# A change to a kernel

A Trainium2 kernel in raw Bass. Each change is traced through the code before it is run; then its result is given, and at the end why.

## The inputs

From the reference program:

~~~python
kernel_name = 'mk_adj_resnorm_d2_adj_r2_a75b9e'
~~~

The reference program's inputs, by name, type and shape:

~~~text
x: float32 [2048, 512]
adj: float32 [2048, 2048]
L0_gnn_W: float32 [8, 512, 64]
L0_gnn_a1: float32 [8, 64]
L0_gnn_a2: float32 [8, 64]
L0_gnn_W1: float32 [256, 512]
L0_gnn_b1: float32 [256]
L0_gnn_W2: float32 [128, 256]
L0_gnn_b2: float32 [128]
L0_gnn_W3: float32 [256, 128]
L0_gnn_b3: float32 [256]
L0_gnn_W4: float32 [512, 256]
L0_gnn_b4: float32 [512]
L1_gnn_rel_pair_index: int32 [10000, 2]
L1_gnn_Wq: float32 [512, 512]
L1_gnn_bq: float32 [512]
L1_gnn_Wk: float32 [512, 512]
L1_gnn_bk: float32 [512]
~~~

## The kernel

This version passes the check below. Parts that the changes do not touch are left out, as marked.

~~~python
import concourse.bass as bass
from concourse import mybir
from contextlib import ExitStack
F32 = mybir.dt.float32
BF16 = mybir.dt.bfloat16
I32 = mybir.dt.int32
ALU = mybir.AluOpType
ACT = mybir.ActivationFunctionType
AX = mybir.AxisListType
P = 128
N, F, H, DH = 2048, 512, 8, 64
NT = N // P
KT = F // P
BLK = 512
NB = N // BLK
TI = BLK // P
E1, E2, E3 = 256, 128, 256
EDGES = 10000
ET = 80
EP = EDGES // ET
TRASH = N * N
CH = 8
SPAN = 78.0
LOW = -44.0
EPS = 1e-5
DIAG = 1e-7
NP_BUF = 4
RING = 4
def build(nc, a):
    ds = bass.ds
    with ExitStack() as ctx:
        def sb(name, shape, dt=F32):
            return ctx.enter_context(nc.sbuf_tensor(name, shape, dt))
        def sem(name):
            return ctx.enter_context(nc.semaphore(name))
        def dram(name, shape, dt=F32):
            return nc.dram_tensor(name, shape, dt).ap()
# ... lines 38 to 45 left out
        U = sb("U", [P, NT, H, DH])
        xs = U[:, :, :, :].rearrange("p j h d -> p j (h d)")
        WT = sb("WT", [P, 52, P])
        arena = sb("arena", [P, 15872])
        ED = sb("ED", [P, NT, H])
# ... lines 51 to 55 left out
        e_col = sb("e_col", [P, NT, 2 * H])
        Wa = sb("Wa", [P, KT, 2 * H])
        bcol = sb("bcol", [P, 5])
        zero = sb("zero", [P, 144])
        ident = sb("ident", [P, P])
# ... lines 61 to 82 left out
        x_in = [arena[:, 6144 + 512 * u:6656 + 512 * u] for u in range(2)]
# ... lines 84 to 87 left out
        s_row = arena[0:H, 8704:10752]
        d_row = arena[0:H, 10752:12800]
        d_lim = sb("d_lim", [H, 4])
        d_diag = sb("d_diag", [H, H])
        f_row = arena[0:ET, 12800:12928]
        pair_rows = adjT[:, 0:10, :].rearrange("p a n -> p (a n)").bitcast(F32)
        raw = U[:, :, :, :].rearrange("p j h d -> p (j h d)")
        w_raw = raw[:, 0:6656]
        W1r = w_raw[:, 0:1024].rearrange("p (o n) -> p o n", o=2)
        W2r = w_raw[:, 1024:1280]
        W3r = w_raw[:, 1280:1536].rearrange("p (o n) -> p o n", o=2)
        W4r = w_raw[:, 1536:2560].rearrange("p (o n) -> p o n", o=4)
        Wqr = w_raw[:, 2560:4608].rearrange("p (o n) -> p o n", o=4)
        Wkr = w_raw[:, 4608:6656].rearrange("p (o n) -> p o n", o=4)
        chunks = ([(W1r[:, o, k * P:(k + 1) * P]) for k in range(4) for o in range(2)]
                  + [W2r[:, k * P:(k + 1) * P] for k in range(2)]
                  + [W3r[:, o, :] for o in range(2)]
# ... lines 105 to 107 left out
        W1T = [WT[:, 2 * k:2 * k + 2, :].rearrange("p o n -> p (o n)") for k in range(4)]
        W2T = [WT[:, 8 + k, :] for k in range(2)]
# ... lines 110 to 120 left out
        z1T = arena[:, 8704:12800].rearrange("p (o n) -> p o n", o=2)
        z2T = arena[:, 12800:14848]
# ... lines 123 to 149 left out
        Z = tab[:, 464:592]
# ... lines 151 to 160 left out
        A = [arena[:, 512 * u:512 * u + 512] for u in range(4)]
# ... lines 162 to 164 left out
        ps = ctx.enter_context(nc.psum_tensor("ps", [P, 8, 512], F32))
        psb = ps[:, :, :].rearrange("p b n -> p (b n)").bitcast(BF16).rearrange("p (b n) -> p b n", b=8)
        consts = sem("consts")
        pairs_in = sem("pairs_in")
        w_in = sem("w_in")
        wh_in = sem("wh_in")
        small_in = sem("small_in")
        b4_in_s = sem("b4_in_s")
        bqk_in = sem("bqk_in")
# ... lines 174 to 183 left out
        wt_sb = sem("wt_sb")
        x_in_s = [sem(f"x_in_s{u}") for u in range(2)]
# ... lines 186 to 195 left out
        r_arg = sem("r_arg")
        r_ready = sem("r_ready")
        ed_ready = sem("ed_ready")
        u_ready = sem("u_ready")
# ... lines 200 to 207 left out
        P_ready = sem("P_ready")
# ... lines 209 to 211 left out
        den_ready = sem("den_ready")
        rden_ready = sem("rden_ready")
        att_ev = sem("att_ev")
# ... lines 215 to 219 left out
        z2_ps, z2_sb = sem("z2_ps"), sem("z2_sb")
# ... lines 221 to 272 left out
                   + [(adj_sb, 3), (adj_dg, 1), (att_ev, 1), (z1_sb, 4), (qk_sb, 2), (x1T_sb, 2), (x1_kept, 2), (P_free, NP_BUF), (A_ready, 4), (A_free, 4), (o_ev, 8)]
                   + [(s, 16) for s in qk_dma + out_dma])
        CHUNKS = ET // CH
        block = ctx.enter_context(nc.Block())
        @block.sync
        def _(sp):
            sp.wait_ge(consts, 1)
# ... lines 280 to 282 left out
                             a["W"][:, k * P:(k + 1) * P, :].rearrange("h p d -> p h d")).then_inc(wh_in, 16)
            for u, name in enumerate(("a1", "a2")):
                sp.dma_start(a_in[u], a[name].rearrange("h d -> (h d)").partition_broadcast(P)).then_inc(wh_in, 16)
            sp.dma_start(W1r, a["W1"].rearrange("(o p) n -> p o n", p=P)).then_inc(w_in, 16)
            sp.dma_start(W2r, a["W2"]).then_inc(w_in, 16)
            sp.dma_start(W3r, a["W3"].rearrange("(o p) n -> p o n", p=P)).then_inc(w_in, 16)
            sp.dma_start(W4r, a["W4"].rearrange("(o p) n -> p o n", p=P)).then_inc(w_in, 16)
            sp.dma_start(Wqr, a["Wq"].rearrange("(o p) n -> p o n", p=P)).then_inc(w_in, 16)
            sp.dma_start(Wkr, a["Wk"].rearrange("(o p) n -> p o n", p=P)).then_inc(w_in, 16)
            for u in range(2):
                sp.dma_start(x_in[u], a["x"][u * P:(u + 1) * P, :]).then_inc(x_in_s[u], 16)
            for c, name, n in ((0, "b1", 2), (2, "b2", 1), (3, "b3", 2)):
                for o in range(n):
                    sp.dma_start(bcol[:, c + o:c + o + 1],
                                 a[name][o * P:(o + 1) * P].unsqueeze(1)).then_inc(small_in, 16)
            sp.dma_start(b4_row[:, :], a["b4"].partition_broadcast(P)).then_inc(b4_in_s, 16)
            for w, name in enumerate(("bq", "bk")):
# ... lines 300 to 303 left out
            sp.dma_start(f_dram, f_row).then_inc(f_out, 16)
            sp.wait_ge(f_out, 16)
            sp.dma_start(pair_rows, f_dram.rearrange("t e -> (t e)").partition_broadcast(P)).then_inc(f_in, 16)
            def load_x(i, u):
                sp.wait_ge(xT_ps, i + (u - 1))
                sp.dma_start(x_in[u], a["x"][ds((i + u) * P, P), :]).then_inc(x_in_s[u], 16)
            def load_adj(i, u):
                sp.wait_ge(adj_cast, i + (u - 1))
                sp.dma_start(adj_raw[u], a["adj"][ds((i + u) * P, P), :]).then_inc(adj_in[u], 16)
# ... lines 313 to 319 left out
            with sp.Fori(NT // 4, NT // 2) as i_:
                for u in range(2):
                    load_adj(i_ * 2, u)
            sp.wait_ge(r_ready, 1)
            r_view = r_dram.rearrange("(g b u) n -> g u b n", b=NB, u=2)
            for h in range(H):
                sp.dma_start(r_view[h // 2, h % 2].unsqueeze(0),
                             s_row[h:h + 1, :].rearrange("p (b n) -> p b n", b=NB)).then_inc(r_out, 16)
            sp.wait_ge(r_out, 16 * H)
            for u in range(2):
                sp.dma_start(r_b[u], r_dram[u, :].partition_broadcast(P)).then_inc(r_in[u], 16)
            for k in range(4):
                sp.dma_start(d_dram[(60 + k) * P * BLK:(61 + k) * P * BLK, :].rearrange("(p m n) o -> p m (n o)", m=4, n=P),
                             zero[:, 0:P].unsqueeze(1).broadcast_to([P, 4, P])).then_inc(zeroed, 16)
            with sp.Fori(0, (NB * H - 2) // 2) as g_:
                g = g_ * 2
                for u in range(2):
                    sp.wait_ge(P_ready, (g + (u + 1)) * NT)
                    sp.dma_start(r_b[u], r_dram[ds(g + (u + 2), 1), :].rearrange("o n -> (o n)").partition_broadcast(P)
                                 ).then_inc(r_in[u], 16)
                for k in range(4):
                    sp.dma_start(d_dram[ds((g * 2 + k) * (P * BLK), P * BLK), :].rearrange("(p m n) o -> p m (n o)", m=4, n=P),
                                 zero[:, 0:P].unsqueeze(1).broadcast_to([P, 4, P])).then_inc(zeroed, 16)
            sp.wait_ge(us_ready, 2 * H)
            sp.dma_start(xs, a["x"].rearrange("(t p) n -> p t n", p=P)).then_inc(x_res_in, 16)
# ... lines 345 to 364 left out
        def _(pool):
            nc.gpsimd.memset(pairs[:, :], 0).then_inc(consts, 1)
            nc.gpsimd.memset(zero[:, :], 0.0).then_inc(consts, 1)
            nc.gpsimd.memset(ones[:, :], 1.0).then_inc(consts, 1)
            nc.gpsimd.memset(cst[:, 0:1], EPS).then_inc(consts, 1)
            nc.gpsimd.memset(cst[:, 1:2], LOW).then_inc(consts, 1)
            nc.gpsimd.memset(cst[:, 2:3], DIAG).then_inc(consts, 1)
            nc.gpsimd.memset(ident[:, :], 0.0).then_inc(consts, 1)
            nc.gpsimd.memset(tri, 1.0).then_inc(consts, 1)
            pool.wait_ge(consts, 8)
            nc.gpsimd.affine_select(ident[:, :], ident[:, :], [[-1, P]], ALU.not_equal, 1.0,
                                    base=0, channel_multiplier=1).then_inc(consts, 1)
            nc.gpsimd.affine_select(tri, tri, [[-1, P]], ALU.is_gt, 0.0,
                                    base=0, channel_multiplier=1).then_inc(consts, 1)
            nc.gpsimd.iota(biota[:, :], [[1, P]], 0, 0, allow_small_or_imprecise_dtypes=True).then_inc(consts, 1)
            nc.gpsimd.iota(eid[:, :], [[1, ET]], 0, ET).then_inc(consts, 1)
            pool.wait_ge(consts, 12)
            nc.gpsimd.tensor_copy(identb[:, :], ident[:, :]).then_inc(consts, 1)
            for s, n in credits:
                pool.sem_inc(s, n)
            pool.wait_ge(idx_ready, 1)
            pool.wait_ge(consts, 13)
            for t in range(ET):
                if t:
                    pool.wait_ge(t_out, 16 * t)
                nc.gpsimd.indirect_dma_start(
                    out=t_dram, out_offset=bass.IndirectOffsetOnAxis(ap=tidx[:, t:t + 1], axis=0),
                    in_=eid[:, t:t + 1], in_offset=None).then_inc(t_out, 16)
            pool.wait_ge(t_out, 16 * ET)
            adj_flat = a["adj"].rearrange("i (j o) -> (i j) o", o=1)
            for t in range(ET):
                nc.gpsimd.indirect_dma_start(
                    out=t_got[:, t:t + 1], out_offset=None, in_=t_dram,
                    in_offset=bass.IndirectOffsetOnAxis(ap=tidx[:, t:t + 1], axis=0)).then_inc(t_in, 16)
                nc.gpsimd.indirect_dma_start(
                    out=adj_got[:, t:t + 1], out_offset=None, in_=adj_flat,
                    in_offset=bass.IndirectOffsetOnAxis(ap=fn_i[:, t:t + 1], axis=0)).then_inc(aj_in, 16)
            for w in range(2):
                pool.wait_ge(qk_dma[w], 16 * (NT + 1))
            pool.wait_ge(x1_kept, NT + 2)
            pool.wait_ge(sq_done, 2 * NT)
            for t in range(ET):
                if t >= RING:
                    pool.wait_ge(rows_used, t - RING + 1)
                nc.gpsimd.indirect_dma_start(
                    out=k_rows[t % RING], out_offset=None, in_=k_dram,
                    in_offset=bass.IndirectOffsetOnAxis(ap=obj_i[:, t:t + 1], axis=0)).then_inc(k_in[t % RING], 16)
                nc.gpsimd.indirect_dma_start(
                    out=q_rows[t % RING], out_offset=None, in_=q_dram,
                    in_offset=bass.IndirectOffsetOnAxis(ap=sub_i[:, t:t + 1], axis=0)).then_inc(q_in[t % RING], 16)
            pool.wait_ge(didx_ready, 1)
            pool.wait_ge(zeroed, 16 * 64)
            for t in range(ET):
                if t % CH == 0:
                    pool.wait_ge(v_ready, 2 + t // CH + 1)
                nc.gpsimd.indirect_dma_start(
                    out=d_dram, out_offset=bass.IndirectOffsetOnAxis(ap=didx[:, t:t + 1], axis=0),
                    in_=v_e[:, t:t + 1], in_offset=None).then_inc(d_out, 16)
        @block.tensor
        def _(pe):
            mm, tr = nc.tensor.matmul, nc.tensor.transpose
            pe.wait_ge(consts, 13)
            pe.wait_ge(fn_ready, 1)
            tr(ps[0:ET, 7, 0:P], fn_f, ident[:, :]).then_inc(fn_ps, 1)
            pe.wait_ge(w_in, 16 * 6)
            for g in range(13):
                pe.wait_ge(wt_sb, g + 1)
                for k in range(4):
                    last = tr(ps[:, g % 2, k * P:(k + 1) * P], chunks[4 * g + k], ident[:, :])
# ... lines 434 to 437 left out
            def x_transposed(i):
                for u in range(2):
                    pe.wait_ge(x_in_s[u], i * 8 + 16)
                    pe.wait_ge(xT_sb, i + (u + 1))
                    for k in range(KT):
                        last = tr(ps[:, 2 + u, k * P:(k + 1) * P], x_in[u][:, k * P:(k + 1) * P], ident[:, :])
                    last.then_inc(xT_ps, 1)
            def x_products(i):
                for u in range(2):
                    pe.wait_ge(xT_sb, i + (u + 3))
                    pe.wait_ge(wh_sb, i + (u + 1))
                    pe.wait_ge(e_sb, i + (u + 1))
                    for k in range(KT):
                        mm(ps[:, 4 + u, :], xT[u][:, k * P:(k + 1) * P], W_in[:, k, :], start=(k == 0), stop=(k == KT - 1))
                    for k in range(KT):
                        last = mm(ps[:, 6 + u, 0:2 * H], xT[u][:, k * P:(k + 1) * P], Wa[:, k, :],
                                  start=(k == 0), stop=(k == KT - 1))
                    last.then_inc(wh_ps, 1)
            def adj_transposed(i, u):
                pe.wait_ge(adj_cast, i + (u + 1))
                for half in range(2):
                    pe.wait_ge(adj_sb, (i + u) * 2 + (half + 2))
                    for k in range(8):
                        j = half * 8 + k
                        last = tr(psb[:, half, k * P:(k + 1) * P], adj_b[u][:, j * P:(j + 1) * P], identb[:, :])
                    last.then_inc(adj_ps, 1)
            with pe.Fori(0, NT // 4) as i_:
                x_transposed(i_ * 2)
                x_products(i_ * 2)
            pe.wait_ge(wt_sb, 2 + 13)
            with pe.Fori(0, NT // 4) as i_:
                x_transposed(i_ * 2 + NT // 2)
                adj_transposed(i_ * 2, 0)
# ... lines 471 to 481 left out
                last.then_inc(rows_ps, 1)
            pe.wait_ge(d_ready, 1)
            mm(ps[:, 6, 0:H], ones[:, :], d_diag[:, :], start=True, stop=True).then_inc(d_ps, 1)
            with pe.Fori(NT // 4, NT // 2) as i_:
                for u in range(2):
                    adj_transposed(i_ * 2, u)
            pe.wait_ge(rows_sb, 8)
            for k in range(8):
                last = mm(ps[:, 2 + k // 4, (k % 4) * P:(k % 4 + 1) * P], ones[:, :], ones[:, :], start=True, stop=True)
            last.then_inc(bank_set, 1)
            with pe.Fori(0, H // 2) as hp:
                with pe.Fori(0, NB // 2) as b2:
                    for v in range(2):
                        m = hp * NB + b2 * 2 + v
                        pe.wait_ge(att_ev, m * 2 + 1)
                        for u in range(2):
                            pe.wait_ge(us_ready, hp * 4 + (2 * u + 2))
                            for j in range(NT):
                                pe.wait_ge(P_ready, m * (2 * NT) + (u * NT + j + 1))
                                mm(ps[:, 2 * v + u, :], Us[u][:, j, :], Pw[j % NP_BUF], start=(j == 0),
                                   stop=(j == NT - 1)).then_inc(P_free, 1)
            pe.wait_ge(wt_sb, 2 + 13)
            with pe.Fori(0, NB // 2) as b2:
                for v in range(2):
                    b = b2 * 2 + v
                    pe.wait_ge(enc_ready, b * 4 + 6)
                    for o in range(2):
                        pe.wait_ge(z1_sb, b * 2 + (o + 1))
                        for k in range(KT):
                            last = mm(ps[:, 2 + 2 * v + o, :], W1T[k][:, o * P:(o + 1) * P],
                                      encT[:, k, ds(b * BLK, BLK)], start=(k == 0), stop=(k == KT - 1))
                        last.then_inc(z1_ps, 1)
            for b in range(NB):
                pe.wait_ge(z1_sb, 4 + 2 * b + 2)
                for k in range(2):
                    last = mm(ps[:, 6 + b % 2, :], W2T[k], z1T[:, k, b * BLK:(b + 1) * BLK], start=(k == 0), stop=(k == 1))
                last.then_inc(z2_ps, 1)
                if b >= 1:
                    pe.wait_ge(z2_sb, b)
            pe.wait_ge(z1_sb, 4 + 2 * NB)
            for b in range(NB):
                pe.wait_ge(z2_sb, b + 1)
                if b == 0:
                    pe.wait_ge(z2_sb, NB)
                if b >= 2:
                    pe.wait_ge(z3_sb, 2 * (b - 1))
# ... lines 528 to 540 left out
            def x1_transposed(t, u):
                pe.wait_ge(x1_ready, t + 1)
                pe.wait_ge(x1T_sb, t + 1)
                for k in range(KT):
                    last = tr(ps[:, 2 + u, k * P:(k + 1) * P], y[u][:, k * P:(k + 1) * P], ident[:, :])
                last.then_inc(x1T_ps, 1)
            def q_and_k(t, u, more=True):
                pe.wait_ge(x1T_sb, t + 3)
                for w, wT in enumerate((WqT, WkT)):
                    pe.wait_ge(qk_sb, t * 2 + (w + 1))
                    for k in range(KT):
                        last = mm(ps[:, 4 + w, :], x1T[u][:, k * P:(k + 1) * P], wT[k],
                                  start=(k == 0), stop=(k == KT - 1))
                    last.then_inc(qk_ps, 1)
                    if w == 0 and more:
                        x1_transposed(t + 1, 1 - u)
# ... lines 557 to 598 left out
            pe.wait_ge(c_ready, 1)
            tr(ps[0:NT, 0, 0:P], c_col, ident[:, :]).then_inc(c_ps, 1)
            pe.wait_ge(t9_ready, 1)
            pe.wait_ge(mg_sb, 2 + CHUNKS)
# ... lines 603 to 626 left out
        def _(act):
            fn = nc.scalar.activation
            act.wait_ge(fn_ps, 1)
            nc.scalar.copy(f_row, ps[0:ET, 7, 0:P]).then_inc(f_row_ready, 1)
            for g in range(13):
                act.wait_ge(wt_ps, g + 1)
                nc.scalar.copy(WT[:, 4 * g:4 * g + 4, :].rearrange("p t n -> p (t n)"), ps[:, g % 2, :]).then_inc(wt_sb, 1)
            def x_copies(i):
                for u in range(2):
                    act.wait_ge(xT_ps, i + (u + 1))
                    act.wait_ge(wh_ps, i + (u + 1))
                    nc.scalar.copy(xT[u], ps[:, 2 + u, :]).then_inc(xT_sb, 1)
            def wh_copies(i):
                for u in range(2):
                    act.wait_ge(wh_ps, i + (u + 3))
                    nc.scalar.copy(U[:, ds(i + u, 1), :, :].rearrange("p o h d -> p (o h d)"),
                                   ps[:, 4 + u, :]).then_inc(wh_sb, 1)
                    nc.scalar.copy(e_col[:, ds(i + u, 1), :], ps[:, 6 + u, 0:2 * H]).then_inc(e_sb, 1)
            def adj_cast_and_sum(i, u):
                act.wait_ge(adj_in[u], i * 8 + 16)
                act.wait_ge(adj_sb, (i + u) * 2 + 1)
                fn(adj_b[u], adj_raw[u], ACT.Copy, accum_out=adj_sum[:, ds(i + u, 1)]).then_inc(adj_cast, 1)
            with act.Fori(0, NT // 4) as i_:
                x_copies(i_ * 2)
# ... lines 651 to 656 left out
            for g in range(4):
                act.wait_ge(rows_ps, g + 1)
                nc.scalar.copy(s_row[:, g * BLK:(g + 1) * BLK], ps[0:H, 2 + 2 * (g % 2), :]).then_inc(rows_sb, 1)
                nc.scalar.copy(d_row[:, g * BLK:(g + 1) * BLK], ps[0:H, 3 + 2 * (g % 2), :]).then_inc(rows_sb, 1)
            with act.Fori(NT // 4, 3 * NT // 8) as i_:
                for u in range(2):
                    adj_cast_and_sum(i_ * 2, u)
            act.wait_ge(r_arg, 1)
            fn(s_row, s_row, ACT.Exp, scale=0.8).then_inc(r_ready, 1)
            act.wait_ge(shift_ready, 1)
            fn(q_col[:, :, :], e_col[:, :, H:2 * H], ACT.Exp, scale=-0.8).then_inc(ed_ready, 1)
            fn(ED[:, :, :], e_col[:, :, H:2 * H], ACT.Exp).then_inc(ed_ready, 1)
            with act.Fori(3 * NT // 8, NT // 2) as i_:
                for u in range(2):
                    adj_cast_and_sum(i_ * 2, u)
            act.wait_ge(u_ready, NT)
            act.wait_ge(r_out, 16 * H)
            def sources(hp, u):
                h = hp * 2 + u
                nc.scalar.copy(Us[u][:, :, u * DH:u * DH + DH], U[:, :, ds(h, 1), :].rearrange("p j o d -> p (j o) d")).then_inc(us_ready, 1)
                nc.scalar.copy(Us[u][:, :, (1 - u) * DH:(2 - u) * DH], ED[:, :, ds(h, 1)].broadcast_to([P, NT, DH])).then_inc(us_ready, 1)
            def denominators(m, v):
                act.wait_ge(P_free, m * (2 * NT) + NP_BUF)
                act.wait_ge(att_ev, m * 2 + 1)
                nc.scalar.copy(den[0:DH, :], ps[DH:P, 2 * (1 - v), :]).then_inc(den_ready, 1)
                nc.scalar.copy(den[DH:P, :], ps[0:DH, 2 * (1 - v) + 1, :]).then_inc(den_ready, 1)
            def pair_denominators(hp):
                with act.Fori(0, NB // 2) as b2:
                    for v in range(2):
                        denominators(hp * NB + b2 * 2 + v, v)
# ... lines 687 to 692 left out
                    act.wait_ge(P_free, hp * (NB * 2 * NT) + ((NB * 2 - 1 + u) * NT + NP_BUF))
                    sources(hp + 1, u)
            pair_denominators(H // 2 - 1)
            denominators(H // 2 * NB, 0)
            act.wait_ge(small_in, 16 * 5)
            with act.Fori(0, NB) as b:
                for k in range(KT):
                    act.wait_ge(min_ready, b * 4 + (k + 1))
                    fn(ebuf[:, k % 2, :], ebuf[:, k % 2, :], ACT.Exp).then_inc(exp_ready, 1)
            with act.Fori(0, NB // 2) as b2:
                for v in range(2):
                    b = b2 * 2 + v
                    for o in range(2):
                        act.wait_ge(z1_ps, b * 2 + (o + 1))
                        fn(z1T[:, o, ds(b * BLK, BLK)], ps[:, 2 + 2 * v + o, :], ACT.Relu,
                           bias=bcol[:, o:o + 1]).then_inc(z1_sb, 1)
            for b in range(NB):
                act.wait_ge(z2_ps, b + 1)
                fn(z2T[:, b * BLK:(b + 1) * BLK], ps[:, 6 + b % 2, :], ACT.Relu, bias=bcol[:, 2:3]).then_inc(z2_sb, 1)
            for b in range(NB):
                for o in range(2):
                    act.wait_ge(z3_ps, b * 2 + o + 1)
                    fn(z3T[:, o, b * BLK:(b + 1) * BLK], ps[:, 2 + 2 * (b % 2) + o, :], ACT.Relu,
                       bias=bcol[:, 3 + o:4 + o]).then_inc(z3_sb, 1)
            act.wait_ge(var_ready, NT)
            fn(rstd[:, :], var[:, :, 1], ACT.Ln, bias=cst[:, 0:1]).then_inc(ln_ready, 1)
            act.wait_ge(ln_ready, 1)
            fn(rstd[:, :], rstd[:, :], ACT.Exp, scale=-0.5).then_inc(rstd_ready, 1)
            with act.Fori(0, NT // 2) as t2:
                for u in range(2):
                    t = t2 * 2 + u
                    act.wait_ge(x1T_ps, t + 1)
                    nc.scalar.copy(x1T[u], ps[:, 2 + u, :]).then_inc(x1T_sb, 1)
                    nc.scalar.copy(xs[:, ds(t, 1), :], y[u]).then_inc(x1_kept, 1)
            act.wait_ge(sq_ready, 1)
            fn(glob[0:1, 2:3], glob[0:1, 2:3], ACT.Ln).then_inc(g1_ready, 1)
            act.wait_ge(g_all, 1)
            fn(glob[:, 5:6], ps[:, 3, 0:1], ACT.Exp, scale=0.5).then_inc(bound_ready, 1)
            act.wait_ge(beta_ready, 1)
            with act.Fori(0, CHUNKS) as c:
                act.wait_ge(e1_arg, c + 1)
                fn(e1[:, ds(c * (CH * H), CH * H)], e1[:, ds(c * (CH * H), CH * H)], ACT.Exp, scale=glob[:, 3:4],
                   bias=cst[:, 1:2]).then_inc(e1_ready, 1)
                act.wait_ge(oh_used, c + 3)
                nc.scalar.copy(ObT[:, ds(c * CH, CH), :].rearrange("p t e -> p (t e)"),
                               ps[:, 2:4, :].rearrange("p b n -> p (b n)")).then_inc(obT_sb, 1)
            act.wait_ge(lse_arg, 1)
            fn(base, base, ACT.Ln).then_inc(lse_ready, 1)
            act.wait_ge(m_ready, 1)
            fn(dterm, Z, ACT.Exp, scale=-1.0, bias=cst[:, 2:3]).then_inc(tabs_ready, 1)
            fn(base, Z, ACT.Exp, scale=-1.0).then_inc(tabs_ready, 1)
            act.wait_ge(p_arg, 1)
            fn(m_e, m_e, ACT.Exp).then_inc(p_exp, 1)
            act.wait_ge(c_ps, 1)
            nc.scalar.copy(c_row, ps[0:NT, 0, 0:P]).then_inc(c_row_ready, 1)
# ... lines 748 to 756 left out
        def _(dve):
            v = nc.vector
            own = [0]
            def own_step(ins):
                own[0] += 1
                ins.then_inc(dve_own, 1)
                dve.wait_ge(dve_own, own[0])
# ... lines 764 to 782 left out
            for k in range(KT):
                for w in range(2):
                    own_step(v.tensor_tensor(wa_tmp, W_in[:, k, :], a_in[w], ALU.mult))
                    v.tensor_reduce(Wa[:, k, w * H:(w + 1) * H], wa_tmp.rearrange("p (h d) -> p h d", h=H),
                                    AX.X, ALU.add).then_inc(wa_ready, 1)
                    dve.wait_ge(wa_ready, 2 * k + w + 1)
            dve.wait_ge(f_in, 16)
# ... lines 790 to 799 left out
            def adj_copies(i, u):
                dve.wait_ge(adj_cast, i + (u + 1))
                dve.wait_ge(adj_dg, i + (u + 1))
                v.scalar_tensor_tensor(out=junk0, in0=adj_b[u].rearrange("p (j n) -> p j n", n=P)[:, ds(i + u, 1), :]
                                       .rearrange("p o n -> p (o n)"), scalar=1.0, in1=identb[:, :], op0=ALU.mult,
                                       op1=ALU.mult, accum_out=adj_diag[:, ds(i + u, 1)]).then_inc(adj_dg, 1)
                for half in range(2):
                    dve.wait_ge(adj_ps, (i + u) * 2 + (half + 1))
                    v.tensor_copy(adjT[:, half * 8:half * 8 + 8, ds((i + u) * P, P)],
                                  psb[:, half, :].rearrange("p (j n) -> p j n", n=P)).then_inc(adj_sb, 1)
# ... lines 810 to 814 left out
            own_step(v.tensor_reduce(d_lim[:, 1:2], d_row, AX.X, ALU.min))
            own_step(v.tensor_tensor(d_lim[:, 2:3], d_lim[:, 0:1], d_lim[:, 1:2], ALU.subtract))
            v.tensor_scalar(d_diag[:, :], ident[0:H, 0:H], d_lim[:, 0:1], None, ALU.mult).then_inc(d_ready, 1)
            own_step(v.tensor_scalar(s_row, s_row, d_lim[:, 0:1], 0.0, ALU.add, ALU.max))
            v.tensor_scalar(s_row, s_row, d_lim[:, 2:3], None, ALU.min).then_inc(r_arg, 1)
            dve.wait_ge(d_ps, 1)
            v.tensor_tensor(e_col[:, :, H:2 * H], e_col[:, :, H:2 * H],
                            ps[:, 6, 0:H].unsqueeze(1).broadcast_to([P, NT, H]), ALU.subtract).then_inc(shift_ready, 1)
            with dve.Fori(NT // 4, NT // 2) as i_:
                for u in range(2):
                    adj_copies(i_ * 2, u)
            dve.wait_ge(ed_ready, 2)
            for j in range(NT):
                v.tensor_tensor(U[:, j, :, :], U[:, j, :, :],
                                ED[:, j, :].unsqueeze(2).broadcast_to([P, H, DH]), ALU.mult).then_inc(u_ready, 1)
            dve.wait_ge(bqk_in, 32)
            dve.wait_ge(bank_set, 1)
            def divide(m, w, step):
                if step == 0:
                    dve.wait_ge(den_ready, m * 2 + 2)
                if step < 4:
                    part = slice(step * P, (step + 1) * P)
                    v.reciprocal(den[:, part], den[:, part]).then_inc(rden_ready, 1)
                else:
                    u = step - 4
                    rows = slice(u * DH, (u + 1) * DH)
                    dve.wait_ge(rden_ready, m * 4 + 4)
                    v.tensor_tensor(enc_all[rows, ds(m * BLK, BLK)], ps[rows, 2 * (1 - w) + u, :], den[rows, :],
                                     ALU.mult).then_inc(att_ev, 1)
            at_slot = {8: 0, 10: 1, 12: 2, 14: 3, 17: 4, 19: 5}
            with dve.Fori(0, H // 2) as hp:
                with dve.Fori(0, NB // 2) as b2:
                    for w in range(2):
                        b = b2 * 2 + w
                        m = hp * NB + b
                        for u in range(2):
                            dve.wait_ge(r_in[u], m * 16 + 16)
                            for j in range(NT):
# ... lines 853 to 855 left out
                                v.scalar_tensor_tensor(out=Pw[j % NP_BUF], in0=r_b[u],
                                                        scalar=q_col[:, j, ds(hp * 2 + u, 1)],
                                                        in1=adjT[:, j, ds(b * BLK, BLK)], op0=ALU.max,
                                                        op1=ALU.mult).then_inc(P_ready, 1)
            for step in range(6):
                divide(H // 2 * NB, 0, step)
            dve.wait_ge(att_ev, NB * H + 3)
            with dve.Fori(0, NB) as b:
                for k in range(KT):
                    dve.wait_ge(enc_ready, b * 4 + (k + 1))
                    v.tensor_scalar(ebuf[:, k % 2, :], encT[:, k, ds(b * BLK, BLK)], 0.0, None, ALU.min).then_inc(min_ready, 1)
                    if k % 2:
                        for s in (k - 1, k):
                            dve.wait_ge(exp_ready, b * 4 + (s + 1))
                            v.scalar_tensor_tensor(out=encT[:, s, ds(b * BLK, BLK)], in0=ebuf[:, s % 2, :], scalar=-1.0,
                                                   in1=encT[:, s, ds(b * BLK, BLK)], op0=ALU.add,
                                                   op1=ALU.max).then_inc(enc_ready, 1)
            dve.wait_ge(b4_in_s, 16)
            dve.wait_ge(x_res_in, 16)
            v.tensor_tensor(xs, xs, b4_row[:, :].unsqueeze(1).broadcast_to([P, NT, F]), ALU.add).then_inc(b4_added, 1)
            dve.wait_ge(b4_added, 1)
            for t in range(NT):
                dve.wait_ge(z4_ps, t + 1)
                v.tensor_tensor(xs[:, t, :], ps[:, 6 + t % 2, :], xs[:, t, :], ALU.add).then_inc(y_ready, 1)
                dve.wait_ge(y_ready, t + 1)
                v.bn_stats(stats[:, t, :], xs[:, t, :]).then_inc(st_ready, 1)
# ... lines 882 to 885 left out
            def normalised(t, u):
                dve.wait_ge(x1_kept, t + 1)
                v.tensor_scalar(y[u], xs[:, ds(t, 1), :].rearrange("p o n -> p (o n)"),
                                var[:, ds(t, 1), 0:1].rearrange("p o n -> p (o n)"),
                                rstd[:, ds(t, 1)], ALU.subtract, ALU.mult).then_inc(x1_ready, 1)
            def q_and_k_biased(t):
                for w in range(2):
                    dve.wait_ge(qk_ps, t * 2 + (w + 1))
                    dve.wait_ge(qk_dma[w], t * 16 + 16)
                    v.tensor_tensor(qk_out[w], ps[:, 4 + w, :], bqk[:, w, :], ALU.add).then_inc(qk_sb, 1)
                    dve.wait_ge(qk_sb, t * 2 + (w + 3))
                    v.tensor_tensor(prod[w], qk_out[w], qk_out[w], ALU.mult).then_inc(sq_done, 1)
                    dve.wait_ge(sq_done, t * 2 + (w + 1))
                    v.tensor_reduce(norms[:, w, ds(t * H, H)], prod[w].rearrange("p (h d) -> p h d", h=H), AX.X,
                                    ALU.add).then_inc(norm_done, 1)
            for u in range(2):
                normalised(u, u)
# ... lines 903 to 939 left out
            def one_hot(c, u, vals, nh):
                one_hot_b(c, u)
                weighted(c, u, vals, nh).then_inc(oh_ready, 1)
            def one_hot_b(c, u):
                v.tensor_tensor(Ob[u], biota[:, :].unsqueeze(1).broadcast_to([P, CH, P]),
                                b_f[:, ds(c * CH, CH)].unsqueeze(2).broadcast_to([P, CH, P]),
                                ALU.is_equal).then_inc(oh_ready, 1)
            def weighted(c, u, vals, nh):
                return v.tensor_tensor(Wc[u][:, 0:CH * NT * nh].rearrange("p (t k h) -> p t k h", t=CH, k=NT),
                                       vals[:, ds(c * CH, CH), :].unsqueeze(2).broadcast_to([P, CH, NT, nh]),
                                       Oa[:, ds(c * CH, CH), :].unsqueeze(3).broadcast_to([P, CH, NT, nh]), ALU.mult)
# ... lines 951 to 1049 left out
            def aggregator(b, jq):
                for u in range(4):
                    n = b * NT + jq * 4 + u
                    dve.wait_ge(A_free, n + 1)
                    v.tensor_tensor(A[u], adjT[:, ds(jq * 4 + u, 1), ds(b * BLK, BLK)].rearrange("p o n -> p (o n)"),
                                    c_b[:, ds(b * BLK, BLK)], ALU.mult).then_inc(A_tmp, 1)
                    dve.wait_ge(A_tmp, n + 1)
                    dve.wait_ge(d_slot[u], b * 64 + jq * 16 + 16)
                    v.tensor_tensor(A[u], A[u], d_in[u], ALU.add).then_inc(A_ready, 1)
# ... lines 1059 to 1084 left out
_INS = {"x": "x", "adj": "adj", "W": "L0_gnn_W", "a1": "L0_gnn_a1", "a2": "L0_gnn_a2",
# ... lines 1086 to 1088 left out
def kernel(**inputs):
# ... lines 1090 to 1095 left out
    for short, name in _INS.items():
        arr = _np.ascontiguousarray(inputs[name])
        arrays[f"in_{short}"] = arr
        args[short] = nc.dram_tensor(f"in_{short}", arr.shape, _mybir.dt.from_np(arr.dtype), kind="ExternalInput").ap()
    args["out"] = nc.dram_tensor("out_0", (N, F), F32, kind="ExternalOutput").ap()
# ... lines 1101 to 1104 left out
~~~

## The check

Each version is built for the chip and then run in the instruction-level simulator with its race detector on. The run must end, and the outputs must be finite and agree with the reference within bounds. A version can fail by a data race, a semaphore race, a deadlock, NaN or inf, wrong values, a read of memory that it has not written, or a refusal by the build. The simulator fills memory that was never written with NaN and refuses most reads of bytes that still belong to an earlier tile.

## Change 1, to the kernel above

~~~diff
--- before.py
+++ after.py
@@ -92,13 +92,13 @@
         f_row = arena[0:ET, 12800:12928]
         pair_rows = adjT[:, 0:10, :].rearrange("p a n -> p (a n)").bitcast(F32)
         raw = U[:, :, :, :].rearrange("p j h d -> p (j h d)")
-        w_raw = raw[:, 0:6656]
+        w_raw = raw[:, 0:2560]
         W1r = w_raw[:, 0:1024].rearrange("p (o n) -> p o n", o=2)
         W2r = w_raw[:, 1024:1280]
         W3r = w_raw[:, 1280:1536].rearrange("p (o n) -> p o n", o=2)
         W4r = w_raw[:, 1536:2560].rearrange("p (o n) -> p o n", o=4)
-        Wqr = w_raw[:, 2560:4608].rearrange("p (o n) -> p o n", o=4)
-        Wkr = w_raw[:, 4608:6656].rearrange("p (o n) -> p o n", o=4)
+        Wqr = arena[:, 12928:14976].rearrange("p (o n) -> p o n", o=4)
+        Wkr = WT[:, 36:52, :].rearrange("p t n -> p (t n)").rearrange("p (o n) -> p o n", o=4)
         chunks = ([(W1r[:, o, k * P:(k + 1) * P]) for k in range(4) for o in range(2)]
                   + [W2r[:, k * P:(k + 1) * P] for k in range(2)]
                   + [W3r[:, o, :] for o in range(2)]
@@ -167,6 +167,9 @@
         consts = sem("consts")
         pairs_in = sem("pairs_in")
         w_in = sem("w_in")
+        wqk_in = sem("wqk_in")
+        wqk_ps = sem("wqk_ps")
+        wqk_sb = sem("wqk_sb")
         wh_in = sem("wh_in")
         small_in = sem("small_in")
         b4_in_s = sem("b4_in_s")
@@ -273,6 +276,7 @@
                    + [(adj_sb, 3), (adj_dg, 1), (att_ev, 1), (z1_sb, 4), (qk_sb, 2), (x1T_sb, 2), (x1_kept, 2), (P_free, NP_BUF), (A_ready, 4), (A_free, 4), (o_ev, 8)]
                    + [(s, 16) for s in qk_dma + out_dma])
         CHUNKS = ET // CH
+        WB = 5
         block = ctx.enter_context(nc.Block())
         @block.sync
         def _(sp):
@@ -283,14 +287,12 @@
                              a["W"][:, k * P:(k + 1) * P, :].rearrange("h p d -> p h d")).then_inc(wh_in, 16)
             for u, name in enumerate(("a1", "a2")):
                 sp.dma_start(a_in[u], a[name].rearrange("h d -> (h d)").partition_broadcast(P)).then_inc(wh_in, 16)
+            for u in range(2):
+                sp.dma_start(x_in[u], a["x"][u * P:(u + 1) * P, :]).then_inc(x_in_s[u], 16)
             sp.dma_start(W1r, a["W1"].rearrange("(o p) n -> p o n", p=P)).then_inc(w_in, 16)
             sp.dma_start(W2r, a["W2"]).then_inc(w_in, 16)
             sp.dma_start(W3r, a["W3"].rearrange("(o p) n -> p o n", p=P)).then_inc(w_in, 16)
             sp.dma_start(W4r, a["W4"].rearrange("(o p) n -> p o n", p=P)).then_inc(w_in, 16)
-            sp.dma_start(Wqr, a["Wq"].rearrange("(o p) n -> p o n", p=P)).then_inc(w_in, 16)
-            sp.dma_start(Wkr, a["Wk"].rearrange("(o p) n -> p o n", p=P)).then_inc(w_in, 16)
-            for u in range(2):
-                sp.dma_start(x_in[u], a["x"][u * P:(u + 1) * P, :]).then_inc(x_in_s[u], 16)
             for c, name, n in ((0, "b1", 2), (2, "b2", 1), (3, "b3", 2)):
                 for o in range(n):
                     sp.dma_start(bcol[:, c + o:c + o + 1],
@@ -304,6 +306,8 @@
             sp.dma_start(f_dram, f_row).then_inc(f_out, 16)
             sp.wait_ge(f_out, 16)
             sp.dma_start(pair_rows, f_dram.rearrange("t e -> (t e)").partition_broadcast(P)).then_inc(f_in, 16)
+            sp.dma_start(Wqr, a["Wq"].rearrange("(o p) n -> p o n", p=P)).then_inc(wqk_in, 16)
+            sp.dma_start(Wkr, a["Wk"].rearrange("(o p) n -> p o n", p=P)).then_inc(wqk_in, 16)
             def load_x(i, u):
                 sp.wait_ge(xT_ps, i + (u - 1))
                 sp.dma_start(x_in[u], a["x"][ds((i + u) * P, P), :]).then_inc(x_in_s[u], 16)
@@ -426,8 +430,8 @@
             pe.wait_ge(consts, 13)
             pe.wait_ge(fn_ready, 1)
             tr(ps[0:ET, 7, 0:P], fn_f, ident[:, :]).then_inc(fn_ps, 1)
-            pe.wait_ge(w_in, 16 * 6)
-            for g in range(13):
+            pe.wait_ge(w_in, 16 * 4)
+            for g in range(WB):
                 pe.wait_ge(wt_sb, g + 1)
                 for k in range(4):
                     last = tr(ps[:, g % 2, k * P:(k + 1) * P], chunks[4 * g + k], ident[:, :])
@@ -464,7 +468,7 @@
             with pe.Fori(0, NT // 4) as i_:
                 x_transposed(i_ * 2)
                 x_products(i_ * 2)
-            pe.wait_ge(wt_sb, 2 + 13)
+            pe.wait_ge(wt_sb, 2 + WB)
             with pe.Fori(0, NT // 4) as i_:
                 x_transposed(i_ * 2 + NT // 2)
                 adj_transposed(i_ * 2, 0)
@@ -482,10 +486,16 @@
                 last.then_inc(rows_ps, 1)
             pe.wait_ge(d_ready, 1)
             mm(ps[:, 6, 0:H], ones[:, :], d_diag[:, :], start=True, stop=True).then_inc(d_ps, 1)
-            with pe.Fori(NT // 4, NT // 2) as i_:
-                for u in range(2):
-                    adj_transposed(i_ * 2, u)
             pe.wait_ge(rows_sb, 8)
+            pe.wait_ge(wqk_in, 32)
+            for first in (4 * WB + 16, 4 * WB):
+                for k in range(16):
+                    last = tr(ps[:, 2 + k // 4, (k % 4) * P:(k % 4 + 1) * P], chunks[first + k], ident[:, :])
+                last.then_inc(wqk_ps, 1)
+                with pe.Fori(*((NT // 4, 3 * NT // 8) if first > 4 * WB else (3 * NT // 8, NT // 2))) as i_:
+                    for u in range(2):
+                        adj_transposed(i_ * 2, u)
+                pe.wait_ge(wqk_sb, 4 if first > 4 * WB else 8)
             for k in range(8):
                 last = mm(ps[:, 2 + k // 4, (k % 4) * P:(k % 4 + 1) * P], ones[:, :], ones[:, :], start=True, stop=True)
             last.then_inc(bank_set, 1)
@@ -500,7 +510,6 @@
                                 pe.wait_ge(P_ready, m * (2 * NT) + (u * NT + j + 1))
                                 mm(ps[:, 2 * v + u, :], Us[u][:, j, :], Pw[j % NP_BUF], start=(j == 0),
                                    stop=(j == NT - 1)).then_inc(P_free, 1)
-            pe.wait_ge(wt_sb, 2 + 13)
             with pe.Fori(0, NB // 2) as b2:
                 for v in range(2):
                     b = b2 * 2 + v
@@ -628,7 +637,7 @@
             fn = nc.scalar.activation
             act.wait_ge(fn_ps, 1)
             nc.scalar.copy(f_row, ps[0:ET, 7, 0:P]).then_inc(f_row_ready, 1)
-            for g in range(13):
+            for g in range(WB):
                 act.wait_ge(wt_ps, g + 1)
                 nc.scalar.copy(WT[:, 4 * g:4 * g + 4, :].rearrange("p t n -> p (t n)"), ps[:, g % 2, :]).then_inc(wt_sb, 1)
             def x_copies(i):
@@ -658,17 +667,20 @@
                 act.wait_ge(rows_ps, g + 1)
                 nc.scalar.copy(s_row[:, g * BLK:(g + 1) * BLK], ps[0:H, 2 + 2 * (g % 2), :]).then_inc(rows_sb, 1)
                 nc.scalar.copy(d_row[:, g * BLK:(g + 1) * BLK], ps[0:H, 3 + 2 * (g % 2), :]).then_inc(rows_sb, 1)
-            with act.Fori(NT // 4, 3 * NT // 8) as i_:
-                for u in range(2):
-                    adj_cast_and_sum(i_ * 2, u)
-            act.wait_ge(r_arg, 1)
-            fn(s_row, s_row, ACT.Exp, scale=0.8).then_inc(r_ready, 1)
             act.wait_ge(shift_ready, 1)
+            fn(ED[:, :, :], e_col[:, :, H:2 * H], ACT.Exp).then_inc(ed_ready, 1)
             fn(q_col[:, :, :], e_col[:, :, H:2 * H], ACT.Exp, scale=-0.8).then_inc(ed_ready, 1)
-            fn(ED[:, :, :], e_col[:, :, H:2 * H], ACT.Exp).then_inc(ed_ready, 1)
-            with act.Fori(3 * NT // 8, NT // 2) as i_:
-                for u in range(2):
-                    adj_cast_and_sum(i_ * 2, u)
+            for step, tile in enumerate((36, 20)):
+                act.wait_ge(wqk_ps, step + 1)
+                for g in range(4):
+                    nc.scalar.copy(WT[:, tile + 4 * g:tile + 4 * g + 4, :].rearrange("p t n -> p (t n)"),
+                                   ps[:, 2 + g, :]).then_inc(wqk_sb, 1)
+                if step == 1:
+                    act.wait_ge(r_arg, 1)
+                    fn(s_row, s_row, ACT.Exp, scale=0.8).then_inc(r_ready, 1)
+                with act.Fori((2 + step) * NT // 8, (3 + step) * NT // 8) as i_:
+                    for u in range(2):
+                        adj_cast_and_sum(i_ * 2, u)
             act.wait_ge(u_ready, NT)
             act.wait_ge(r_out, 16 * H)
             def sources(hp, u):
@@ -693,12 +705,15 @@
                     act.wait_ge(P_free, hp * (NB * 2 * NT) + ((NB * 2 - 1 + u) * NT + NP_BUF))
                     sources(hp + 1, u)
             pair_denominators(H // 2 - 1)
-            denominators(H // 2 * NB, 0)
-            act.wait_ge(small_in, 16 * 5)
-            with act.Fori(0, NB) as b:
+            def elu_exp(b):
                 for k in range(KT):
                     act.wait_ge(min_ready, b * 4 + (k + 1))
                     fn(ebuf[:, k % 2, :], ebuf[:, k % 2, :], ACT.Exp).then_inc(exp_ready, 1)
+            elu_exp(0)
+            denominators(H // 2 * NB, 0)
+            with act.Fori(1, NB) as b:
+                elu_exp(b)
+            act.wait_ge(small_in, 16 * 5)
             with act.Fori(0, NB // 2) as b2:
                 for v in range(2):
                     b = b2 * 2 + v
@@ -815,18 +830,21 @@
             own_step(v.tensor_reduce(d_lim[:, 1:2], d_row, AX.X, ALU.min))
             own_step(v.tensor_tensor(d_lim[:, 2:3], d_lim[:, 0:1], d_lim[:, 1:2], ALU.subtract))
             v.tensor_scalar(d_diag[:, :], ident[0:H, 0:H], d_lim[:, 0:1], None, ALU.mult).then_inc(d_ready, 1)
-            own_step(v.tensor_scalar(s_row, s_row, d_lim[:, 0:1], 0.0, ALU.add, ALU.max))
-            v.tensor_scalar(s_row, s_row, d_lim[:, 2:3], None, ALU.min).then_inc(r_arg, 1)
             dve.wait_ge(d_ps, 1)
             v.tensor_tensor(e_col[:, :, H:2 * H], e_col[:, :, H:2 * H],
                             ps[:, 6, 0:H].unsqueeze(1).broadcast_to([P, NT, H]), ALU.subtract).then_inc(shift_ready, 1)
+            own_step(v.tensor_scalar(s_row, s_row, d_lim[:, 0:1], 0.0, ALU.add, ALU.max))
+            v.tensor_scalar(s_row, s_row, d_lim[:, 2:3], None, ALU.min).then_inc(r_arg, 1)
+            dve.wait_ge(ed_ready, 2)
             with dve.Fori(NT // 4, NT // 2) as i_:
                 for u in range(2):
                     adj_copies(i_ * 2, u)
-            dve.wait_ge(ed_ready, 2)
-            for j in range(NT):
-                v.tensor_tensor(U[:, j, :, :], U[:, j, :, :],
-                                ED[:, j, :].unsqueeze(2).broadcast_to([P, H, DH]), ALU.mult).then_inc(u_ready, 1)
+                    for k in range(2):
+                        j = i_ * 4 + (2 * u + k - NT)
+                        v.tensor_tensor(U[:, ds(j, 1), :, :].rearrange("p o h d -> p (o h) d"),
+                                        U[:, ds(j, 1), :, :].rearrange("p o h d -> p (o h) d"),
+                                        ED[:, ds(j, 1), :].rearrange("p o h -> p (o h)").unsqueeze(2).broadcast_to([P, H, DH]),
+                                        ALU.mult).then_inc(u_ready, 1)
             dve.wait_ge(bqk_in, 32)
             dve.wait_ge(bank_set, 1)
             def divide(m, w, step):
@@ -857,10 +875,7 @@
                                                         scalar=q_col[:, j, ds(hp * 2 + u, 1)],
                                                         in1=adjT[:, j, ds(b * BLK, BLK)], op0=ALU.max,
                                                         op1=ALU.mult).then_inc(P_ready, 1)
-            for step in range(6):
-                divide(H // 2 * NB, 0, step)
-            dve.wait_ge(att_ev, NB * H + 3)
-            with dve.Fori(0, NB) as b:
+            def elu(b):
                 for k in range(KT):
                     dve.wait_ge(enc_ready, b * 4 + (k + 1))
                     v.tensor_scalar(ebuf[:, k % 2, :], encT[:, k, ds(b * BLK, BLK)], 0.0, None, ALU.min).then_inc(min_ready, 1)
@@ -870,6 +885,14 @@
                             v.scalar_tensor_tensor(out=encT[:, s, ds(b * BLK, BLK)], in0=ebuf[:, s % 2, :], scalar=-1.0,
                                                    in1=encT[:, s, ds(b * BLK, BLK)], op0=ALU.add,
                                                    op1=ALU.max).then_inc(enc_ready, 1)
+            dve.wait_ge(att_ev, 2 * (H // 2 * NB) + 1)
+            dve.wait_ge(P_ready, NB * H * NT)
+            with dve.Fori(0, NB - 1) as b:
+                elu(b)
+            for step in range(6):
+                divide(H // 2 * NB, 0, step)
+            dve.wait_ge(att_ev, NB * H + 3)
+            elu(NB - 1)
             dve.wait_ge(b4_in_s, 16)
             dve.wait_ge(x_res_in, 16)
             v.tensor_tensor(xs, xs, b4_row[:, :].unsqueeze(1).broadcast_to([P, NT, F]), ALU.add).then_inc(b4_added, 1)
~~~

### Trace

**Step 1. The hunks, in order.**
- `w_raw` shrinks to 2560 columns. `Wqr` moves to arena 12928:14976 and `Wkr` to `WT[:, 36:52]`.
- New semaphores `wqk_in`, `wqk_ps`, `wqk_sb`, and `WB = 5`.
- SP: the first `x_in` loads move earlier. The Wq and Wk loads move after the `f_in` DMA.
- PE: `w_in` target 64, five weight groups, and `wt_sb` target 7. Wq and Wk are transposed through banks 2 to 5 around the split adj loop. The `wt_sb` wait before the z1 products goes.
- ACT: exps reordered, wqk copies added, `r_ready` later. `elu_exp(0)` goes before the last `denominators`, and the `small_in` wait goes later.
- DVE: the `s_row` steps go after the shift, U scaling moves into the adj loop, and `elu(0..2)` goes before the last `divide`.

**Step 2. Weight groups.** W1, W2 and W3 give 8 + 2 + 2 chunks, and W4 (1024 columns) gives 8, so 20 in all, which is `4 * WB`. Four DMAs raise `w_in` to 64, matching `16 * 4`. With the credit of 2 that `2 + 13` implied, `2 + WB` means all five copies are done. W1 to W4 use tiles 0 to 19, so the z1 wait that was removed is covered by the earlier `pe.wait_ge(wt_sb, 2 + WB)`. Closed.

**Step 3. Wq and Wk storage.** `Wkr` spans 16 × 128 = 2048 columns, equal to 4 × 512. Its raw bytes are overwritten by the copies to tile 36. Could a copy land before a transpose has read its chunk? The increment is on the sixteenth transpose, and ACT waits `wqk_ps` 1. The Trainium skill's TensorE page states that MATMULs start and complete in program order, and a transpose is a MATMUL. Closed. The first reads of `Wqr` and `Wkr` follow `pe.wait_ge(wqk_in, 32)`, which is both DMAs in full. The other tenants of arena 12928:14976 before that are on lines left out.

**Step 4. Banks 2 to 5 around these transposes.** The earlier readers are the eight row copies, and `rows_sb` 8 precedes the writes. Wk goes to banks 2 to 5 and ACT copies `2 + g` for g = 0..3. PE waits `wqk_sb` 4 before Wq and 8 before the ones products in banks 2 and 3. The adj transposes use banks 0 and 1. No overlap is left here.

**Step 5. The adj loops for deadlock.** ACT step 0 runs `i_` = 4, 5 (tiles 8 to 11), and step 1 runs 6, 7 (tiles 12 to 15). PE uses the same split. ACT first needs `shift_ready`, which needs `d_ps`, which PE issues before any new wait. DVE then waits `ed_ready` 2, which ACT raises before its wqk copies. At tile 10 ACT waits `adj_sb` 21. With 3 credits that is 18 copies, so tile 8 is finished, and DVE has already passed `ed_ready`. PE's `wqk_sb` 4 comes from copies that precede ACT's casts. `r_arg` follows only DVE work before its adj loop. SP's adj loads do not wait on `r_ready`. No cycle.

**Step 6. U scaling.** j = 4·i_ + 2u + k − 16. For i_ = 4 it is 0 to 3, for i_ = 5 it is 4 to 7, and for i_ = 7 it is 12 to 15. That is sixteen increments, as `act.wait_ge(u_ready, NT)` asks. ED is covered by `ed_ready` 2. Closed.

**Step 7. The last block's ELU order.** `H // 2 * NB` = 16. `att_ev` starts at 1 and each of `divide(0..15)` adds 2, giving 33, which is the new DVE wait. `divide(16)` brings it to 35 = `NB * H + 3`. `divide` at m finishes the block of m − 1, so `divide(16)` delivers head pair 3, block 3. `elu(0..2)` touches only blocks 0 to 2, so `encT` is ready for them. ACT's `denominators(16, 0)` waits `att_ev` 33 and `P_free` 516, both reachable. The exp counts agree in order (block 0, then 1 to 3). No deadlock. `ebuf`'s place is on a line left out; the `P_ready` 512 wait orders DVE's own earlier reads only, so that aliasing stays open.

**Step 8. Who was held back by the old order?** `enc_ready` was formerly raised only after `att_ev` 35, so it also told PE that the last division had left PSUM. Now `elu(0)` raises it earlier. What else keeps PE away from the last accumulators?

The m = 15 products have v = 1 and write `ps[:, 2 * v + u, :]`, banks 2 and 3. Their readers are `denominators(16, 0)`, which copies `ps[DH:P, 2 * (1 - v), :]` and the following bank, so 2 and 3, and `divide(16, 0, step)` at steps 4 and 5, which reads `ps[rows, 2 * (1 - w) + u, :]`, again 2 and 3.

PE's next instructions after the attention loops are the z1 products. For b = 0, v = 0 the target is `ps[:, 2 + 2 * v + o, :]`, banks 2 and 3, with `start=(k == 0)`. The waits are `enc_ready` 6 and `z1_sb` 1 or 2. `z1_sb` has 4 credits, so it passes at once. `enc_ready` must hold a credit of 2, since DVE's first two k steps wait for 1 and 2 before raising it. Six is then met by the four increments of `elu(0)`.

**Step 9. Following that to the machine.** DVE runs `elu(0)`, `elu(1)`, `elu(2)` and only then `divide(16)`. After `elu(0)` and its own m = 15 products, PE may overwrite banks 2 and 3. ACT's denominator copies and DVE's final multiply wait for nothing that PE's z1 write waits for in return. No `att_ev` or `den_ready` wait stands between the attention loop and z1 on PE; those lines are printed contiguously. The removed `wt_sb` wait would not have helped. PE's write and the ACT and DVE reads of the same banks are therefore unordered. The Trainium skill's PSUM page says that two engines on one bank and quadrant at once raise `PSUM_COLLISION`, and that a synchronised order is software's duty.

The values would suffer too. PE can write b = 0 during DVE's `elu(1)` and `elu(2)`, and `divide(16)` then multiplies z1 sums instead of attention sums.

**Step 10. Remaining places.** `small_in` is still waited before the first `bcol` bias. `elu(NB - 1)` with a plain integer indexes block 3 correctly. `s_row` is still produced before `r_arg`, and its DMA follows `r_ready`.

**Step 11. Weighing.** The unordered access to banks 2 and 3 exists in the program whatever the timing, and it precedes any output comparison. Wrong values are its consequence, seen later. The `ebuf` and arena questions rest on unseen lines and do not change this. The forecast is a data race between PE's first z1 products and the last denominators and division.

Verdict before the run: it fails with a data race (chance of passing: 4 in 100).

### Result

The version failed with a data race.

~~~text
PsumBankConflict: PSUM bank conflict (core 0): PE WRITE(ps) and the earlier Activation READ(ps) both use PSUM bank 2, partitions 64-95, and nothing orders them: the earlier instruction is Activation instruction #142 and engine PE is only synchronized with Activation instructions through #141.
Prior Instruction I-4105 : ACT TensorCopy wait:S[att_ev]>=33 out=[dt.float32@den_set:[[512, 64], [1, 512]]] in=[dt.float32@ps_set+263168:[[4096, 64], [1, 512]]]  update:S[den_ready]++1
Current Instruction I-2772 :  PE Matmult out=[dt.float32@ps_set+1024:[[4096, 128], [1, 512]]] in=[dt.float32@arena_set:R[PE_tmp_2770][[15872, 128], [1, 512]], dt.float32@WT_set:[[6656, 128], [1, 128]]] start_tensor_calc=True stop_tensor_calc=False tile_size=(128, 128) tile_position=(0, 0) 
Prior Instruction Traceback:
  File 
~~~

## Trying a fix

Steps 8 and 9 found this fault: instruction I-4105 is the first copy of `denominators(16, 0)`, waiting `att_ev` 33; I-2772 opens the z1 products in bank 2. A repair must keep early z1 off banks 2 and 3, without postponing it until `divide(16)`.

~~~diff
--- before.py
+++ after.py
@@ -518,5 +518,5 @@
                         pe.wait_ge(z1_sb, b * 2 + (o + 1))
                         for k in range(KT):
-                            last = mm(ps[:, 2 + 2 * v + o, :], W1T[k][:, o * P:(o + 1) * P],
+                            last = mm(ps[:, 4 * (1 - v) + o, :], W1T[k][:, o * P:(o + 1) * P],
                                       encT[:, k, ds(b * BLK, BLK)], start=(k == 0), stop=(k == KT - 1))
                         last.then_inc(z1_ps, 1)
@@ -720,5 +720,5 @@
                     for o in range(2):
                         act.wait_ge(z1_ps, b * 2 + (o + 1))
-                        fn(z1T[:, o, ds(b * BLK, BLK)], ps[:, 2 + 2 * v + o, :], ACT.Relu,
+                        fn(z1T[:, o, ds(b * BLK, BLK)], ps[:, 4 * (1 - v) + o, :], ACT.Relu,
                            bias=bcol[:, o:o + 1]).then_inc(z1_sb, 1)
             for b in range(NB):
~~~

z1 alternates between banks 4, 5 and 0, 1. Banks 4 and 5 are idle; the last readers of 0 and 1 precede `att_ev` 33, hence `enc_ready` 6. Four `z1_sb` credits still match four banks. Before z3 enters banks 2 and 3, `z1_sb` 12 orders ACT and `enc_ready` 18 orders DVE. No wait is added, so no new deadlock arises. Unseen aliases of `ebuf` or the arena remain the main risk. Chance of passing: 88 in 100.

The patched version passed the check.

The run confirms that z1 in banks 4, 5, 0 and 1 passes with the early ELU kept; the patched version was not run on a chip. It cures the fault with no added wait and gives up no overlap. No other printed place needs the same mend. The sentence above that a repair "must" keep early z1 off banks 2 and 3 is too strong: a PE wait for `att_ev` 35 before z1 would also order the accesses, at the price of that overlap. No hunk was tested alone.

## Why change 1 failed

The deciding rule is a skill page's: accesses by two engines to one PSUM bank and quadrant must be ordered. In the passing kernel DVE ran all `divide` steps and waited for `att_ev` at `NB * H + 3` before any ELU, so `enc_ready` implied drained banks. A chip would be harmed by `PSUM_COLLISION` and bad reads if the accesses overlap, or by overwritten sums if PE's write comes before the reads; neither was run there.

The trace in hindsight. Steps 8 and 9 decided it, and both hold. Recounted: `att_ev` 1 + 16 × 2 = 33, then 35; `P_free` 16 × 32 + 4 = 516; `P_ready` 8 × 4 × 16 = 512; the U-scaling index j runs 0 to 15. The credit of 2 in `enc_ready` and the placing of `ebuf` and of the arena's other tenants rested on left-out lines. The pass of the patched version shows that those doubts trip no check in the simulator. The DVE half of the pair, `divide`, follows from the printed lines, but the message names only the ACT read.

To carry over. When a stage is moved ahead of the drain of a PSUM accumulator, check whether the semaphore that this stage raises was also the only thing telling PE that the bank was free; follow PE's next write to that bank back to every reader.
